# A change to a kernel

A Trainium2 kernel in Tile for eight cores. Each change is traced through the code before it is run; then its result is given, and at the end why.

## The inputs

From the reference program:

~~~python
kernel_name = 'mk_seq_postln_d1_jaxref_r8_73ab13'
~~~

The reference program's inputs, by name, type and shape, before any split over the cores:

~~~text
L0_attn_x: bfloat16 [2, 1024, 256]
L0_attn_qkv: bfloat16 [256, 768]
L0_attn_o_proj: bfloat16 [256, 256]
L0_attn_gamma: bfloat16 [256]
L0_attn_beta: bfloat16 [256]
L0_ffn_wq: bfloat16 [256, 2048]
L0_ffn_bq: bfloat16 [2048]
L0_ffn_wk: bfloat16 [256, 2048]
L0_ffn_bk: bfloat16 [2048]
L0_ffn_wv: bfloat16 [256, 2048]
L0_ffn_bv: bfloat16 [2048]
L0_ffn_wo: bfloat16 [2048, 256]
L0_ffn_bo: bfloat16 [256]
L0_ffn_ln1_w: bfloat16 [256]
L0_ffn_ln1_b: bfloat16 [256]
L0_ffn_ln2_w: bfloat16 [256]
L0_ffn_ln2_b: bfloat16 [256]
L0_ffn_w_gate: bfloat16 [256, 4]
L0_ffn_we1: bfloat16 [4, 256, 256]
L0_ffn_be1: bfloat16 [4, 256]
L0_ffn_we2: bfloat16 [4, 256, 256]
L0_ffn_be2: bfloat16 [4, 256]
~~~

## The kernel

This version passes the check below. Parts that the changes do not touch are left out, as marked.

~~~python
# ... lines 1 to 3 stand in the diff
import concourse.bass as bass
from concourse import mybir
from concourse.replica_groups import (
    PhysicalAddress,
    get_dma_mask_from_physical,
    logical_to_physical_core_id,
)
BF = mybir.dt.bfloat16
F16 = mybir.dt.float16
I32 = mybir.dt.int32
F32 = mybir.dt.float32
U32 = mybir.dt.uint32
ACT = mybir.ActivationFunctionType
ALU = mybir.AluOpType
AX = mybir.AxisListType
CHUNKS = ((0, 3), (3, 1))
# ... lines 20 to 22 left out
SCALE_B = 1.0 / math.sqrt(128.0)
NEG = -1.0e30
# ... lines 25 to 36 left out
def block_of(pos):
    return pos if pos < 4 else 11 - pos
def rope_tables():
    inv = 1.0 / 10000.0 ** (np.arange(0, 128, 2, dtype=np.float32) / 128.0)
    tok = np.concatenate([np.arange(block_of(p) * 128, block_of(p) * 128 + 128) for p in range(8)])
# ... lines 42 to 46 left out
def key_masks():
    m = np.zeros((4, 128, 8, 128), np.float32)
    t = np.arange(128)[:, None]
    q = np.arange(128)[None, :]
    tri = np.where(t <= q, 0.0, NEG)
    for j in range(4):
        for kb in range(8):
            own = j if kb < 4 else 7 - j
            m[j, :, kb, :] = 0.0 if kb < own else (tri if kb == own else NEG)
    return m.reshape(512, 1024).astype(ml_dtypes.bfloat16)
def send(cc, arm, sem, transfers, engines_each):
    base = arm.logical - arm.logical % 8
    entries = []
    for r, dst, src in transfers:
        phys = logical_to_physical_core_id(base + r, arm.node_id_4, trn_type="TRN2")
        entries.append((get_dma_mask_from_physical(arm.pa.phys, phys), PhysicalAddress.from_phys(phys), dst, src))
    taken, out = 0, []
    for mask, pa, dst, src in sorted(entries, key=lambda e: bin(e[0]).count("1")):
# ... lines 65 to 69 left out
        out.append(
# ... lines 71 to 77 left out
def kernel(tc, ins, outs):
# ... lines 79 to 81 left out
    PE, DVE, SC, GP = nc.tensor, nc.vector, nc.scalar, nc.gpsimd
# ... lines 83 to 93 left out
    ):
        def ps(shape, dtype=F32, name="ps"):
            return pa_.tile(shape, dtype, name=name, tag="ps")
        def po(shape, dtype=F32, name="po"):
            return po_.tile(shape, dtype, name=name, tag="po")
        def big(shape, dtype=F32, name="sT"):
            return pb.tile(shape, dtype, name=name, tag="sT")
# ... lines 101 to 119 left out
        xo = cp.tile([128, 2, 256], BF, name="xo")
# ... lines 121 to 124 left out
        mask = cp.tile([128, 8, 128], BF, name="mask")
# ... lines 126 to 128 left out
        wq = cp.tile([128, 2, 512], BF, name="wq")
        nc.sync.dma_start(out=wq[:], in_=g["ffn_wq"][:, :].rearrange("(k p) n -> p k n", p=128))
        wk = cp.tile([128, 2, 512], BF, name="wk")
        nc.sync.dma_start(out=wk[:], in_=g["ffn_wk"][:, :].rearrange("(k p) n -> p k n", p=128))
        cosT = cp.tile([128, 1024], F16, name="cosT")
        nc.sync.dma_start(out=cosT[:], in_=cos_d[:])
        nsin = cp.tile([128, 1024], F16, name="nsin")
        nc.sync.dma_start(out=nsin[0:64], in_=sin_d[64:128, :])
        nc.sync.dma_start(out=nsin[64:128], in_=sin_d[0:64, :])
        sinT = cp.tile([128, 1024], F16, name="sinT")
# ... lines 139 to 141 left out
        wv = cp.tile([128, 2, 512], BF, name="wv")
        nc.sync.dma_start(out=wv[:], in_=g["ffn_wv"][:, :].rearrange("(k p) n -> p k n", p=128))
        bv16 = colvec("ffn_bv", 4)
        bo_b = cp.tile([128, 256], BF, name="bo_b")
        nc.sync.dma_start(out=bo_b[:], in_=g["ffn_bo"][:].partition_broadcast(128))
        wo = cp.tile([128, 16, 256], BF, name="wo")
# ... lines 148 to 150 left out
        be1t = cp.tile([128, 4, 2], BF, name="be1t")
        nc.sync.dma_start(out=be1t[:], in_=g["ffn_be1"][:, :].rearrange("e (k p) -> p e k", p=128))
        be2 = cp.tile([4, 256], BF, name="be2")
        nc.sync.dma_start(out=be2[:], in_=g["ffn_be2"][:, :])
        wg = cp.tile([128, 2, 4], BF, name="wg")
        nc.sync.dma_start(out=wg[:], in_=g["ffn_w_gate"][:, :].rearrange("(k p) n -> p k n", p=128))
        we1 = cp.tile([128, 4, 2, 256], BF, name="we1")
        nc.sync.dma_start(out=we1[:], in_=g["ffn_we1"][:, :, :].rearrange("e (k p) n -> p e k n", p=128))
        we2 = cp.tile([128, 4, 2, 256], BF, name="we2")
        nc.sync.dma_start(out=we2[:], in_=g["ffn_we2"][:, :, :].rearrange("e (k p) n -> p e k n", p=128))
        ident = cp.tile([128, 128], BF, name="ident")
        GP.memset(ident[:], 1.0)
        GP.affine_select(out=ident[:], in_=ident[:], pattern=[[1, 128]], compare_op=ALU.is_equal, fill=0.0, base=0, channel_multiplier=-1)
        ident16 = cp.tile([128, 128], F16, name="ident16")
        GP.tensor_copy(out=ident16[:], in_=ident[:])
        tri = cp.tile([128, 128], F32, name="tri")
        GP.memset(tri[:], 0.0)
        GP.affine_select(out=tri[:], in_=tri[:], pattern=[[-1, 128]], compare_op=ALU.is_ge, fill=NEG, base=0, channel_multiplier=1)
        iot = cp.tile([128, 4], F32, name="iot")
        for e in range(4):
            GP.memset(iot[:, e : e + 1], float(e))
        ones_c = cp.tile([128, 1], BF, name="ones_c")
        GP.memset(ones_c[:], 1.0 / 64.0)
        mean_m = cp.tile([128, 128], F32, name="mean_m")
        GP.memset(mean_m[:], 1.0 / 128.0)
        eps_t = cp.tile([128, 1], F32, name="eps_t")
        GP.memset(eps_t[:], EPS)
        eps2_t = cp.tile([128, 1], F32, name="eps2_t")
        GP.memset(eps2_t[:], EPS * EPS)
        def preload(func, dep):
            w = sp.tile([128, 1], F32, name="warm")
            SC.activation(out=w[:], in_=dep, func=func, scale=0.0)
        preload(ACT.Sqrt, eps_t[:])
        zeros = cp.tile([128, 512], BF, name="zeros")
        DVE.memset(zeros[:], 0.0)
        def keep_warm(lhsT, rhs, n):
# ... lines 187 to 193 stand in the diff
            DVE.bn_aggr(out=mv, in_=st[:])
        def root(var, n, mul=1.0, eps=None):
            sd = sp.tile([128, 8], F32, name="sd")
            SC.activation(out=sd[:, 0:n], in_=var, func=ACT.Sqrt, scale=mul, bias=(eps or eps_t)[:])
            return sd
        def rsqrt_act(dst, var, n, mul=1.0, eps=None):
            sd = root(var, n, mul, eps)
            DVE.reciprocal(out=dst, in_=sd[:, 0:n])
            return sd
        wT = cp.tile([128, 3, 2, 256], F16, name="wT")
        for i in range(3):
            pw = ps([128, 2, 256], BF)
            for c in range(2):
                for k in range(2):
                    PE.transpose(pw[:, c, k * 128 : k * 128 + 128], wa[:, k, i * 256 + c * 128 : i * 256 + c * 128 + 128], ident[:])
            SC.copy(out=wT[:, i], in_=pw[:])
            if i == 1:
                M = cp.tile([128, 2, 256], F16, name="M")
                pM = ps([128, 2, 256])
                for d1 in range(2):
                    for c in range(2):
                        PE.matmul(pM[:, d1], lhsT=wT[:, 0, c, d1 * 128 : d1 * 128 + 128], rhs=wT[:, 1, c], start=c == 0, stop=c == 1)
                SC.copy(out=M[:], in_=pM[:])
# ... lines 217 to 223 left out
        zo = cp.tile([128, 2, 256], F16, name="zo")
        zoT = cp.tile([128, 2, 256], F16, name="zoT")
        ptz = [po([128, 256], F16) for _ in range(2)]
        if True:
            for b in range(2):
                DVE.tensor_scalar(out=zo[:, b], in0=xo[:, b], scalar1=mvo[:, b, 0:1], scalar2=ro[:, b : b + 1], op0=ALU.subtract, op1=ALU.mult)
                for k in range(2):
                    PE.transpose(ptz[k][:, b * 128 : b * 128 + 128], zo[:, b, k * 128 : k * 128 + 128], ident16[:])
            DVE.tensor_scalar(out=zoT[:, 0], in0=ptz[0][:], scalar1=gamA[:, 0:1], scalar2=betA[:, 0:1], op0=ALU.mult, op1=ALU.add)
            SC.activation(out=zoT[:, 1], in_=ptz[1][:], func=ACT.Identity, scale=gamA[:, 1:2], bias=betA[:, 1:2])
        q2 = cp.tile([128, 2, 256], F16, name="q2A")
        for d in range(2):
            pq2 = po([128, 256])
            for k in range(2):
                PE.matmul(pq2[:], lhsT=M[:, k, d * 128 : d * 128 + 128], rhs=zoT[:, k], start=k == 0, stop=k == 1)
            SC.copy(out=q2[:, d], in_=pq2[:])
        mvk = cp.tile([128, 8, 2], F32, name="mvk")
        rk = cp.tile([128, 8], F32, name="rk")
        zk = cp.tile([128, 8, 256], F16, name="zk")
        zT = cp.tile([128, 2, 1024], F16, name="zT")
        for hf in range(2):
            pzt = [ps([128, 512], F16) for _ in range(2)]
            for tt in range(hf * 4, hf * 4 + 4, 2):
                for t in range(tt, tt + 2):
                    stats(mvk[:, t], xk[:, t])
                sd = rsqrt_act(rk[:, tt : tt + 2], mvk[:, tt : tt + 2, 1], 2)
                if tt == 6:
                    preload(ACT.Exp, sd[:, 0:1])
                for t in range(tt, tt + 2):
                    DVE.tensor_scalar(out=zk[:, t], in0=xk[:, t], scalar1=mvk[:, t, 0:1], scalar2=rk[:, t : t + 1], op0=ALU.subtract, op1=ALU.mult)
                    for d in range(2):
                        PE.transpose(pzt[d][:, (t % 4) * 128 : (t % 4) * 128 + 128], zk[:, t, d * 128 : d * 128 + 128], ident16[:])
            SC.activation(out=zT[:, 0, hf * 512 : hf * 512 + 512], in_=pzt[0][:], func=ACT.Identity, scale=gamA[:, 0:1], bias=betA[:, 0:1])
            DVE.tensor_scalar(out=zT[:, 1, hf * 512 : hf * 512 + 512], in0=pzt[1][:], scalar1=gamA[:, 1:2], scalar2=betA[:, 1:2], op0=ALU.mult, op1=ALU.add)
        wvo = cp.tile([128, 2, 256], F16, name="wvo")
        pw = ps([128, 2, 256])
# ... lines 260 to 269 left out
        DVE.tensor_copy(out=betB[:], in_=pbv[:].unsqueeze(2).to_broadcast([128, 2, 128]))
# ... lines 271 to 282 left out
        rl_all = rl_chk[:, 0:32].rearrange("p (h q) -> p h q", h=4)
# ... lines 284 to 287 left out
        hsend = [cp.tile([128, 2, 128], F16, name=f"hsend{b}") for b in range(2)]
        x1 = cp.tile([128, 2, 256], F32, name="x1")
        x1b = cp.tile([128, 2, 256], F32, name="x1b")
        def scores_A_fast():
            for part in range(2):
                sT = big([128, 1024])
                n = 256 if part == 0 else 128
                for i in range(4):
                    kb = part * 4 + i
                    c = sT[:, i * n : i * n + n]
                    for d in range(2):
                        PE.matmul(c, lhsT=zT[:, d, kb * 128 : kb * 128 + 128], rhs=q2[:, d, 256 - n : 256], start=d == 0, stop=False, skip_group_check=True)
                    PE.matmul(sT[:, i * n : i * n + 128], lhsT=ident[:], rhs=mask[:, kb], start=False, stop=True, skip_group_check=True)
                SC.activation(out=pTA[:, part * 8 : part * 8 + 4 * n // 128].rearrange("p a b -> p (a b)"), in_=sT[:, 0 : 4 * n], func=ACT.Exp, scale=1.0 / 16.0)
            preload(ACT.Sqrt, sT[:, 511:512])
        def stage_A():
            uP = [po([128, 256]) for _ in range(2)]
            for d in range(2):
                for kb in range(8):
                    if kb < 4:
                        PE.matmul(uP[d][:], lhsT=zk[:, kb, d * 128 : d * 128 + 128], rhs=pTA[:, 2 * kb : 2 * kb + 2].rearrange("p a b -> p (a b)"), start=kb == 0, stop=False, skip_group_check=True)
                    else:
                        PE.matmul(uP[d][:, 128:256], lhsT=zk[:, kb, d * 128 : d * 128 + 128], rhs=pTA[:, 4 + kb], start=False, stop=kb == 7, skip_group_check=True)
            DVE.tensor_scalar(out=uT[:, 0], in0=uP[0][:], scalar1=1.0 / 64.0, scalar2=None, op0=ALU.mult)
            SC.activation(out=uT[:, 1], in_=uP[1][:], func=ACT.Copy, scale=1.0 / 64.0)
            lP = ps([128, 2])
            for kb in range(4):
                PE.matmul(lP[:, 0:1], lhsT=pTA[:, 2 * kb], rhs=ones_c[:], start=kb == 0, stop=kb == 3)
            for kb in range(8):
                PE.matmul(lP[:, 1:2], lhsT=pTA[:, 2 * kb + 1 if kb < 4 else 4 + kb], rhs=ones_c[:], start=kb == 0, stop=kb == 7)
            DVE.reciprocal(out=rlA, in_=lP[:])
            pys = [po([128, 256]) for _ in range(2)]
            for b in range(2):
                py = pys[b]
                for d in range(2):
                    PE.matmul(py[:], lhsT=uT[:, d, b * 128 : b * 128 + 128], rhs=wvo[:, d], start=d == 0, stop=d == 1)
            for b in range(2):
                py = pys[b]
                DVE.scalar_tensor_tensor(out=u[:, b], in0=py[:], scalar=rlA[:, b : b + 1], in1=x2[:, b], op0=ALU.mult, op1=ALU.add)
                stats(mvu[:, b], u[:, b])
                rsqrt_act(ru[:, 0, b : b + 1], mvu[:, b : b + 1, 1], 1, mul=1.0 + EPS, eps=eps2_t)
                DVE.tensor_scalar(out=z1[:, b], in0=u[:, b], scalar1=mvu[:, b, 0:1], scalar2=ru[:, 0, b : b + 1], op0=ALU.subtract, op1=ALU.mult)
                pz = [ps([128, 128], F16) for _ in range(2)]
                for k in range(2):
                    PE.transpose(pz[k][:], z1[:, b, k * 128 : k * 128 + 128], ident16[:])
                SC.activation(out=hsend[b][:, 0], in_=pz[0][:], func=ACT.Identity, scale=ln1w[:, 0:1], bias=ln1b[:, 0:1])
                DVE.tensor_scalar(out=hsend[b][:, 1], in0=pz[1][:], scalar1=ln1w[:, 1:2], scalar2=ln1b[:, 1:2], op0=ALU.mult, op1=ALU.add)
        hT = [cp.tile([128, 4, 2, 128], F16, name=f"hT{b}") for b in range(2)]
        osend = [cp.tile([128, 4, n, 2, 128], F16, name=f"osend{c}") for c, (_, n) in enumerate(CHUNKS)]
        orecv = [cp.tile([128, 4, n, 2, 128], F16, name=f"orecv{c}") for c, (_, n) in enumerate(CHUNKS)]
        def exchange(stream, dst, src):
            with tc.collective(replica_groups=GROUPS, shared_outs=[dst[:]], sems=1, stream=stream) as cc:
                for arm in tc.SwitchCoreId([mybir.EngineType.Pool], n=N_ARMS):
# ... lines 341 to 343 left out
        def gather_h(stream):
            for b in range(2):
                exchange(f"{stream}{b}", hT[b], lambda r: hsend[b][:])
        def swap_heads(stream, c):
            exchange(f"{stream}{c}", orecv[c], lambda r: osend[c][:, r])
        def residual():
            rsqrt_act(ru[:, 1], mvu[:, :, 1], 2)
            preload(ACT.Exp, hsend[1][:, 0, 0:1])
            for b in range(2):
                DVE.tensor_scalar(out=x1[:, b], in0=u[:, b], scalar1=mvu[:, b, 0:1], scalar2=ru[:, 1, b : b + 1], op0=ALU.subtract, op1=ALU.mult)
                DVE.tensor_tensor(out=x1b[:, b], in0=x1[:, b], in1=bo_b[:], op=ALU.add)
        V = cp.tile([128, 8, 4, 129], F16, name="V")
# ... lines 356 to 457 stand in the diff
        hn = cp.tile([128, 2, 256], F16, name="hn")
        hnT = cp.tile([128, 2, 2, 128], F16, name="hnT")
        xh = cp.tile([128, 2, 256], F32, name="xh")
        comb = cp.tile([128, 2, 4], F32, name="comb")
        comb16 = cp.tile([128, 2, 4], F16, name="comb16")
        combT = cp.tile([4, 2, 128], F16, name="combT")
        hm = cp.tile([128, 4, 2, 256], F16, name="hm")
        ysend = [cp.tile([128, 256], BF, name=f"ysend{b}") for b in range(2)]
        mvy = cp.tile([128, 2, 2], F32, name="mvy")
        ry = cp.tile([128, 2], F32, name="ry")
        acc = cp.tile([128, 2, 256], F32, name="acc")
        oh = cp.tile([128, 2, 2, 4], F32, name="oh")
# ... lines 470 to 484 stand in the diff
            i8 = sp.tile([128, 2, 8], U32, name="i8")
            tg = sp.tile([128, 2, 4], F32, name="tg")
            th4 = sp.tile([128, 2, 4], F32, name="th4")
            den = sp.tile([128, 2, 4], F32, name="den")
            e4 = sp.tile([128, 2, 4], F32, name="e4")
            es = sp.tile([128, 2], F32, name="es")
# ... lines 491 to 502 stand in the diff
            def expert_in(e, i):
                ph = big([128, 256])
                for k in range(2):
                    PE.matmul(ph[:], lhsT=we1[:, e, k, i * 128 : i * 128 + 128], rhs=hnT[:, k].rearrange("p a b -> p (a b)"), start=k == 0, stop=k == 1)
                SC.activation(out=hm[:, e, i], in_=ph[:], func=ACT.Gelu, bias=be1[:, e, i : i + 1])
            def expert_out(e):
                for b in range(2):
                    for i in range(2):
                        PE.matmul(py[b][e // 2][:, e % 2], lhsT=hm[:, e, i, b * 128 : b * 128 + 128], rhs=we2[:, e, i], start=i == 0, stop=i == 1)
            def mix(b, e):
                DVE.scalar_tensor_tensor(out=acc[:, b], in0=py[b][1][:, e - 2], scalar=comb[:, b, e : e + 1], in1=(xh if e == 2 else acc)[:, b], op0=ALU.mult, op1=ALU.add)
            DVE.tensor_tensor(out=hB[:, 0], in0=pas[0][:], in1=x1b[:, 0], op=ALU.add)
            DVE.memset(g8[:], -3.0e38)
            DVE.bn_stats(out=sth[0][:], in_=hB[:, 0])
            DVE.tensor_tensor(out=hB[:, 1], in0=pas[1][:], in1=x1b[:, 1], op=ALU.add)
# ... lines 518 to 529 stand in the diff
            for b in range(2):
                GP.tensor_tensor(out=xh[:, b], in0=x1[:, b], in1=hB[:, b], op=ALU.add)
            pg = po([128, 2, 4])
            for b in range(2):
                for k in range(2):
                    PE.matmul(pg[:, b], lhsT=hnT[:, k, b], rhs=wg[:, k], start=k == 0, stop=k == 1)
            DVE.tensor_copy(out=g8[:, :, 0:4], in_=pg[:])
            py = [[t([128, 2, 256]) for _ in range(2)] for t in (ps, po)]
            for b in range(2):
                DVE.max(out=v8[:, b], in_=g8[:, b])
            DVE.tensor_tensor(out=tg[:], in0=v8[:, :, 0:4], in1=v8[:, :, 0:1].to_broadcast([128, 2, 4]), op=ALU.subtract)
            expert_in(0, 0)
            expert_in(0, 1)
            SC.activation(out=th4[:], in_=tg[:], func=ACT.Tanh, scale=0.5)
            for b in range(2):
                DVE.max_index(out=i8[:, b], in_max=v8[:, b], in_values=g8[:, b])
            DVE.tensor_scalar(out=den[:], in0=th4[:], scalar1=-1.0, scalar2=1.0, op0=ALU.mult, op1=ALU.add)
            DVE.tensor_copy(out=fi[:], in_=i8[:, :, 0:2])
            DVE.reciprocal(out=den[:], in_=den[:])
            DVE.scalar_tensor_tensor(out=e4[:], in0=th4[:], scalar=1.0, in1=den[:], op0=ALU.add, op1=ALU.mult)
# ... lines 550 to 552 left out
            def hot(b, k):
                DVE.tensor_scalar(out=oh[:, k, b], in0=iot[:], scalar1=fi[:, b, k : k + 1], scalar2=0.5, op0=ALU.is_equal, op1=ALU.mult)
            hot(0, 0)
            DVE.tensor_reduce(out=es[:], in_=e4[:], axis=AX.X, op=ALU.add)
            hot(0, 1)
            DVE.reciprocal(out=es[:], in_=es[:])
            DVE.scalar_tensor_tensor(out=df[:], in0=e4[:, :, 1], scalar=-1.0, in1=es[:], op0=ALU.add, op1=ALU.mult)
# ... lines 560 to 562 left out
            SC.activation(out=th[:], in_=df[:], func=ACT.Tanh, scale=-0.5)
            DVE.tensor_tensor(out=half_sum[:], in0=oh[:, 0], in1=oh[:, 1], op=ALU.add)
            DVE.tensor_tensor(out=half_dif[:], in0=oh[:, 0], in1=oh[:, 1], op=ALU.subtract)
            expert_in(2, 1)
            expert_out(1)
            expert_in(3, 0)
            expert_in(3, 1)
            expert_out(2)
            for to in (comb, comb16):
                for b in range(2):
                    DVE.scalar_tensor_tensor(out=to[:, b], in0=half_dif[:, b], scalar=th[:, b : b + 1], in1=half_sum[:, b], op0=ALU.mult, op1=ALU.add)
            pcT = big([4, 2, 128], F16)
# ... lines 575 to 583 stand in the diff
            preload(ACT.Sqrt, part[:, 1, 1, 0:1])
            pm = [big([128, 256]) for _ in range(2)]
            for b in range(2):
                PE.matmul(pm[b][:], lhsT=combT[:, b], rhs=be2[:], start=True, stop=False)
                for e in range(2):
# ... lines 589 to 594 stand in the diff
            DVE.tensor_tensor(out=acc[:, 0], in0=pm[0][:], in1=acc[:, 0], op=ALU.add)
            DVE.tensor_tensor(out=acc[:, 1], in0=pm[1][:], in1=acc[:, 1], op=ALU.add)
            DVE.bn_stats(out=sty[0][:], in_=acc[:, 0])
            DVE.bn_stats(out=sty[1][:], in_=acc[:, 1])
            sdy = []
            for b in range(2):
                DVE.bn_aggr(out=mvy[:, b], in_=sty[b][:])
                sdy.append(root(mvy[:, b : b + 1, 1], 1))
            for b in range(2):
                DVE.reciprocal(out=ry[:, b : b + 1], in_=sdy[b][:, 0:1])
                DVE.tensor_scalar(out=ysend[b][:], in0=acc[:, b], scalar1=mvy[:, b, 0:1], scalar2=ry[:, b : b + 1], op0=ALU.subtract, op1=ALU.mult)
        def scores_A_safe():
            for b in range(2):
                nk = 4 + 4 * b
                sT = big([128, 1024])
                for half in range(1 + b):
                    c = sT[:, half * 512 : half * 512 + 512]
                    for d in range(2):
                        PE.matmul(c, lhsT=q2[:, d, b * 128 : b * 128 + 128], rhs=zT[:, d, half * 512 : half * 512 + 512], start=d == 0, stop=False, skip_group_check=True)
                    if half == b:
                        for i in range(4):
                            PE.matmul(c[:, i * 128 : i * 128 + 128], lhsT=mask[:, half * 4 + i], rhs=ident[:], start=False, stop=True, skip_group_check=True)
                probs_safe(sT, [(0, nk * 128)], 1.0 / 16.0, {kb: (pTA[:, (2 * kb + b) if kb < 4 else 4 + kb]) for kb in range(nk)})
        def probs_safe(s, ranges, scale, dst):
            m2 = sp.tile([128, 2], F32, name="m2")
            for i, (lo, hi) in enumerate(ranges):
                DVE.tensor_reduce(out=m2[:, i : i + 1], in_=s[:, lo:hi], axis=AX.X, op=ALU.max)
            if len(ranges) == 2:
                DVE.tensor_tensor(out=m2[:, 0:1], in0=m2[:, 0:1], in1=m2[:, 1:2], op=ALU.max)
            DVE.tensor_scalar(out=m2[:, 1:2], in0=m2[:, 0:1], scalar1=-scale, scalar2=None, op0=ALU.mult)
            pr = wp.tile([128, 1024], BF, name="pt0", bufs=2)
            for lo, hi in ranges:
                SC.activation(out=pr[:, lo:hi], in_=s[:, lo:hi], func=ACT.Exp, scale=scale, bias=m2[:, 1:2])
            for kb, to in dst.items():
                tp = po([128, 128], BF)
                PE.transpose(tp[:], pr[:, kb * 128 : kb * 128 + 128], ident[:])
                DVE.tensor_copy(out=to, in_=tp[:])
        def head_safe(h):
            qh, kh = rt["q", h], rt["k", h]
            P = {}
            for qp in range(8):
                ranges = [(0, (qp + 1) * 128)] if qp < 4 else [(0, 512), (qp * 128, 1024)]
                keys = [kp for kp in range(8) if block_of(kp) <= block_of(qp)]
                sT = big([128, 1024])
                for half in range(2 if qp >= 4 else 1):
                    PE.matmul(sT[:, half * 512 : half * 512 + 512], lhsT=qh[:, qp * 128 : qp * 128 + 128], rhs=kh[:, half * 512 : half * 512 + 512], start=True, stop=True)
                DVE.tensor_tensor(out=sT[:, qp * 128 : qp * 128 + 128], in0=sT[:, qp * 128 : qp * 128 + 128], in1=tri[:], op=ALU.add)
                pq = wp.tile([128, 1024], BF, name=f"pt{1 + qp % 5}", bufs=2)
                for kp in keys:
                    P[kp, qp] = pq[:, kp * 128 : kp * 128 + 128]
                probs_safe(sT, ranges, SCALE_B, {kp: P[kp, qp] for kp in keys})
                if qp % 4 == 3:
                    weighted(h, P, qp // 4)
        scores_A_fast()
        stage_A()
        gather_h("ag")
        residual()
        bq, bk, bv = f32("bq", bq16), f32("bk", bk16), f32("bv", bv16)
        ln2w, ln2b, be1 = f32("ln2w", ln2w16), f32("ln2b", ln2b16), f32("be1", be1t)
        fin = [cp.tile([128, 8, 256], BF, name=f"fin{b}") for b in range(2)]
# ... lines 655 to 679 stand in the diff
            DVE.scalar_tensor_tensor(out=okc[:, cs], in0=rl_chk[:, cs], scalar=hi, in1=okc[:, cs], op0=ALU.is_le, op1=ALU.mult)
        okm = cp.tile([128, 1], F32, name="okm")
        DVE.tensor_reduce(out=okm[:], in_=okc[:], axis=AX.X, op=ALU.min)
        okall = cp.tile([128, 8, 1], F32, name="okall")
        with tc.collective(replica_groups=GROUPS, shared_outs=[okall[:]], sems=1, stream="flag") as cc:
            cc.remote_dma_broadcast_einops(okall[:], okm[:], remote_sem=cc.sems[0], repeat="R p f -> S p R f")
            cc.wait_inc(cc.sems[0], 16, acquire=[okall[:]])
        okr = cp.tile([128, 1], F32, name="okr")
# ... lines 688 to 698 stand in the diff
            for b in range(2):
                with tc.collective(replica_groups=GROUPS, shared_outs=[fin[b][:]], sems=1, stream=f"{stream}{b}") as cc:
                    for arm in tc.SwitchCoreId([mybir.EngineType.Pool], n=N_ARMS):
                        rank = arm.logical % 8
                        r = rank % 4
                        slot = rank // 4 * 4 + (r if b == 0 else 3 - r)
                        send(cc, arm, cc.sems[0], [(0, fin[b][:, slot], ysend[b][:])], 8)
                        if rank == 0:
                            cc.wait_inc(cc.sems[0], 64, acquire=[fin[b][:]])
                for bb in range(2):
                    (nc.sync, nc.scalar)[bb].dma_start(out=orr[:, bb, 4 * b : 4 * b + 4], in_=fin[b][:, 4 * bb : 4 * bb + 4])
        with tc.If(okv > 0) as cmp:
            deliver("fin")
        with cmp.Else():
            scores_A_safe()
# ... lines 714 to 722 stand in the diff
            stage_C()
            deliver("fin_safe")
~~~

## The check

Each version is built for the chip and then run in the instruction-level simulator with its race detector on. The run must end, and the outputs must be finite and agree with the reference within bounds. A version can fail by a data race, a semaphore race, a deadlock, NaN or inf, wrong values, a read of memory that it has not written, or a refusal by the build. The simulator fills memory that was never written with NaN and refuses most reads of bytes that still belong to an earlier tile. Tile gives a tile its slot at its first write; tiles of one tag take their slots in the order in which the code first writes them, while other ready work may be reordered; a deadlock over slots is found when the kernel is built. The race detector takes semaphore waits and drains, with what follows from them, as order. Queue order serves between TensorE's matmuls and transposes, except in the row-tile case below; on another engine it does not order a compute instruction's write after an earlier compute instruction's read, whatever the distance. It also counts as data races, when nothing orders them, two engines on one PSUM bank and 32-partition quadrant, reads included; two matmuls from different row tiles of one tiling mode into one bank and quadrant; and two Pool instructions in which different Q7 cores both read or both write the same 16 partitions, the cores being counted from each operand's start partition. A wait on an engine's compute instruction covers its earlier compute instructions. Most reads of SBUF or PSUM bytes last written under another tensor's name are refused, padding included.

## Change 1, to the kernel above

~~~diff
--- before.py
+++ after.py
@@ -1,3 +1,4 @@
+import contextlib
 import math
 import ml_dtypes
 import numpy as np
@@ -187,7 +188,9 @@
             t = big([128, 1024])
             for _ in range(n):
                 PE.matmul(t[:, 0 : rhs.shape[-1]], lhsT=lhsT, rhs=rhs, start=True, stop=True)
-        keep_warm(zeros[:, 0:128], zeros[:], 10)
+        def fill(n):
+            keep_warm(zeros[:, 0:128], zeros[:], n)
+        fill(10)
         def stats(mv, src):
             st = sp.tile([128, 6], F32, name="st")
             DVE.bn_stats(out=st[:], in_=src)
@@ -356,102 +359,111 @@
         GP.memset(V[:, :, :, 128:129], 1.0)
         qk = [cp.tile([128, 2, 1024], F16, name=f"qk{h}") for h in range(4)]
         rt = {(nm, h): qk[h][:, i] for h in range(4) for i, nm in enumerate("qk")}
-        def values():
-            for pos in range(8):
-                pvv = ps([128, 4, 128])
+        def value_block(pos, n, tile, copy):
+            for i in range(n):
                 for k in range(2):
-                    PE.matmul(pvv[:].rearrange("p a b -> p (a b)"), lhsT=hT[pos // 4][:, pos % 4, k], rhs=wv[:, k], start=k == 0, stop=k == 1)
-                (SC.copy if pos % 2 else DVE.tensor_copy)(out=V[:, pos, :, 0:128], in_=pvv[:])
-        def project(h, direct=False, Ts=(0, 1)):
-            for T in Ts:
-                qf = wp.tile([128, 2, 512], F16, name="qf")
-                for i, (w, bias) in enumerate(((wq, bq), (wk, bk))):
-                    pq = ps([128, 512])
-                    for k in range(2):
-                        PE.matmul(pq[:], lhsT=w[:, k, h * 128 : h * 128 + 128], rhs=hT[T][:, :, k], start=k == 0, stop=k == 1)
-                    SC.activation(out=qf[:, i], in_=pq[:], func=ACT.Identity, bias=bias[:, h : h + 1])
-                cs = slice(T * 512, T * 512 + 512)
+                    PE.matmul(tile[:, i * 512 : i * 512 + 512], lhsT=hT[pos // 4][:, (pos + i) % 4, k], rhs=wv[:, k], start=k == 0, stop=k == 1)
+            copy(out=V[:, pos : pos + n, :, 0:128], in_=tile[:, 0 : n * 512].rearrange("p (n a b) -> p n a b", n=n, a=4))
+        def project(h, T, swap=True):
+            qf = wp.tile([128, 2, 512], F16, name="qf")
+            for i, (w, bias) in enumerate(((wq, bq), (wk, bk))):
+                pq = ps([128, 512])
+                for k in range(2):
+                    PE.matmul(pq[:], lhsT=w[:, k, h * 128 : h * 128 + 128], rhs=hT[T][:, :, k], start=k == 0, stop=k == 1)
+                SC.activation(out=qf[:, i], in_=pq[:], func=ACT.Identity, bias=bias[:, h : h + 1])
+            qs = None
+            if swap:
+                qs = wp.tile([128, 2, 512], F16, name="qs")
+                nc.sync.dma_start(out=qs[0:64], in_=qf[64:128])
+                nc.sync.dma_start(out=qs[64:128], in_=qf[0:64])
+            return qf, qs
+        def rope_cos(T, qf):
+            t1 = wp.tile([128, 2, 512], F16, name="t1")
+            DVE.tensor_tensor(out=t1[:], in0=qf[:], in1=cosT[:, T * 512 : T * 512 + 512].unsqueeze(1).to_broadcast([128, 2, 512]), op=ALU.mult)
+            return t1
+        def rope_sin(h, T, qf, qs, t1):
+            cs = slice(T * 512, T * 512 + 512)
+            us = wp.tile([128, 2, 512], F16, name="us")
+            if qs is None:
                 sin_b = sinT[:, cs].unsqueeze(1).to_broadcast([128, 2, 512])
-                us = wp.tile([128, 2, 512], F16, name="us")
-                if direct:
-                    DVE.tensor_tensor(out=us[0:64], in0=qf[64:128], in1=sin_b[64:128], op=ALU.mult)
-                    DVE.tensor_tensor(out=us[64:128], in0=qf[0:64], in1=sin_b[0:64], op=ALU.mult)
-                else:
-                    qs = wp.tile([128, 2, 512], F16, name="qs")
-                    nc.sync.dma_start(out=qs[0:64], in_=qf[64:128])
-                    nc.sync.dma_start(out=qs[64:128], in_=qf[0:64])
-                    DVE.tensor_tensor(out=us[:], in0=qs[:], in1=nsin[:, cs].unsqueeze(1).to_broadcast([128, 2, 512]), op=ALU.mult)
-                t1 = wp.tile([128, 2, 512], F16, name="t1")
-                DVE.tensor_tensor(out=t1[:], in0=qf[:], in1=cosT[:, cs].unsqueeze(1).to_broadcast([128, 2, 512]), op=ALU.mult)
-                DVE.tensor_tensor(out=qk[h][:, :, cs], in0=t1[:], in1=us[:], op=ALU.add)
-        def prepare(h):
-            qh, kh = rt["q", h], rt["k", h]
-            sN = (po if h == 0 else ps)([128, 128])
-            PE.matmul(sN[:], lhsT=qh[:, 0:128], rhs=kh[:, 0:128], start=True, stop=True)
+                DVE.tensor_tensor(out=us[0:64], in0=qf[64:128], in1=sin_b[64:128], op=ALU.mult)
+                DVE.tensor_tensor(out=us[64:128], in0=qf[0:64], in1=sin_b[0:64], op=ALU.mult)
+            else:
+                DVE.tensor_tensor(out=us[:], in0=qs[:], in1=nsin[:, cs].unsqueeze(1).to_broadcast([128, 2, 512]), op=ALU.mult)
+            DVE.tensor_tensor(out=qk[h][:, :, cs], in0=t1[:], in1=us[:], op=ALU.add)
+        def rope(h, T, qf, qs):
+            rope_sin(h, T, qf, qs, rope_cos(T, qf))
+        def corner(h, bank):
+            PE.matmul(bank[:, 0:128], lhsT=rt["q", h][:, 0:128], rhs=rt["k", h][:, 0:128], start=True, stop=True)
+            return bank[:, 0:128]
+        def shift(sN, pC):
+            mx = sp.tile([128, 2], F32, name="mx")
+            DVE.tensor_reduce(out=mx[:, 1:2], in_=sN, axis=AX.X, op=ALU.max)
             sm0 = wp.tile([128, 128], F32, name="sm0")
-            DVE.tensor_tensor(out=sm0[:], in0=sN[:], in1=tri[:], op=ALU.add)
-            mx = sp.tile([128, 2], F32, name="mx")
-            DVE.tensor_reduce(out=mx[:, 1:2], in_=sN[:], axis=AX.X, op=ALU.max)
+            DVE.tensor_tensor(out=sm0[:], in0=sN, in1=tri[:], op=ALU.add)
+            PE.matmul(pC, lhsT=mean_m[:], rhs=mx[:, 1:2], start=True, stop=True)
             DVE.tensor_reduce(out=mx[:, 0:1], in_=sm0[:], axis=AX.X, op=ALU.max)
-            pC = (po if h == 0 else ps)([128, 1])
-            PE.matmul(pC[:], lhsT=mean_m[:], rhs=mx[:, 1:2], start=True, stop=True)
             nb = sp.tile([128, 2], F32, name="nb")
-            DVE.tensor_scalar(out=nb[:, 1:2], in0=pC[:], scalar1=-SCALE_B, scalar2=-10.0, op0=ALU.mult, op1=ALU.add)
+            DVE.tensor_scalar(out=nb[:, 1:2], in0=pC, scalar1=-SCALE_B, scalar2=-10.0, op0=ALU.mult, op1=ALU.add)
             DVE.tensor_scalar(out=nb[:, 0:1], in0=mx[:, 0:1], scalar1=-SCALE_B, scalar2=None, op0=ALU.mult)
+            return sm0, nb
+        def first_probs(sm0, nb):
             p0 = wp.tile([128, 128], BF, name="p0")
             SC.activation(out=p0[:], in_=sm0[:], func=ACT.Exp, scale=SCALE_B, bias=nb[:, 0:1])
-            pp0 = (po if h == 0 else ps)([128, 128], BF)
-            PE.transpose(pp0[:], p0[:], ident[:])
+            return p0
+        def first_block(h, p0, cols):
+            pp0 = cols.bitcast(BF)
+            PE.transpose(pp0, p0[:], ident[:])
             p0T = wp.tile([128, 128], BF, name="p0T")
-            DVE.tensor_copy(out=p0T[:], in_=pp0[:])
-            return nb, p0T
-        def probs_fast(h, nb, p0T):
+            DVE.tensor_copy(out=p0T[:], in_=pp0)
+            P[h][0, 0] = p0T[:]
+        groups = [
+            [(0, 1, 3), (1, 1, 3)],
+            [(2, 2, 2), (3, 3, 1)],
+            [(0, 4, 4), (1, 4, 4)],
+            [(2, 4, 4), (3, 4, 4)],
+            [(4, 4, 1), (5, 4, 2)],
+            [(7, 4, 4), (6, 4, 3)],
+        ]
+        def probs(h, gi, nb):
             qh, kh = rt["q", h], rt["k", h]
-            P = {}
-            groups = [
-                [(0, 1, 3), (1, 1, 3)],
-                [(2, 2, 2), (3, 3, 1)],
-                [(0, 4, 4), (1, 4, 4)],
-                [(2, 4, 4), (3, 4, 4)],
-                [(4, 4, 1), (5, 4, 2)],
-                [(7, 4, 4), (6, 4, 3)],
-            ]
-            for gi, items in enumerate(groups):
-                sT = big([128, 1024])
-                pt = wp.tile([128, 1024], BF, name=f"pt{gi}", bufs=2)
-                c0 = col = 128 if gi == 0 else 0
-                for kp, q0, n in items:
-                    PE.matmul(sT[:, col : col + n * 128], lhsT=kh[:, kp * 128 : kp * 128 + 128], rhs=qh[:, q0 * 128 : (q0 + n) * 128], start=True, stop=True)
-                    for i in range(n):
-                        P[kp, q0 + i] = pt[:, col + i * 128 : col + i * 128 + 128]
-                    col += n * 128
-                SC.activation(out=pt[:, c0:col], in_=sT[:, c0:col], func=ACT.Exp, scale=SCALE_B, bias=nb[:, 1:2])
-                for kp, q0, n in items:
-                    if q0 <= kp < q0 + n:
-                        blk = P[kp, kp]
-                        GP.affine_select(out=blk, in_=blk, pattern=[[1, 128]], compare_op=ALU.is_ge, fill=0.0, base=0, channel_multiplier=-1)
-            P[0, 0] = p0T[:]
-            if h == 3:
-                preload(ACT.Sqrt, sT[:, 0:1])
-            return P
-        def weighted(h, P, only=None):
-            for T in range(2) if only is None else [only]:
-                for half in range(2):
-                    q0 = T * 4 + half * 2
-                    bank = po([128, 512])
-                    pO = bank[:, 0:258].rearrange("p (a b) -> p a b", a=2)
-                    poT = bank[:, 258:386].bitcast(F16).rearrange("p (a b) -> p a b", a=2)
-                    for i in range(2):
-                        qp = q0 + i
-                        keys = [kp for kp in range(8) if block_of(kp) <= block_of(qp)]
-                        for n, kp in enumerate(keys):
-                            PE.matmul(pO[:, i], lhsT=P[kp, qp], rhs=V[:, kp, h], start=n == 0, stop=n == len(keys) - 1)
-                    DVE.reciprocal(out=rl_all[:, h, q0 : q0 + 2], in_=pO[:, :, 128])
-                    o = wp.tile([128, 2, 128], F16, name="o")
-                    DVE.tensor_tensor(out=o[:], in0=pO[:, :, 0:128], in1=rl_all[:, h, q0 : q0 + 2].unsqueeze(2).to_broadcast([128, 2, 128]), op=ALU.mult)
-                    for i in range(2):
-                        PE.transpose(poT[:, i], o[:, i], ident16[:])
-                    DVE.tensor_scalar(out=osend[h // 3][:, half * 2 : half * 2 + 2, h % 3, T], in0=poT, scalar1=bv[:, h : h + 1], scalar2=None, op0=ALU.add)
+            sT = big([128, 1024])
+            pt = wp.tile([128, 1024], BF, name=f"pt{gi}", bufs=2)
+            c0 = col = 128 if gi == 0 else 0
+            for kp, q0, n in groups[gi]:
+                PE.matmul(sT[:, col : col + n * 128], lhsT=kh[:, kp * 128 : kp * 128 + 128], rhs=qh[:, q0 * 128 : (q0 + n) * 128], start=True, stop=True)
+                for i in range(n):
+                    P[h][kp, q0 + i] = pt[:, col + i * 128 : col + i * 128 + 128]
+                col += n * 128
+            SC.activation(out=pt[:, c0:col], in_=sT[:, c0:col], func=ACT.Exp, scale=SCALE_B, bias=nb[:, 1:2])
+            for kp, q0, n in groups[gi]:
+                if q0 <= kp < q0 + n:
+                    blk = P[h][kp, kp]
+                    GP.affine_select(out=blk, in_=blk, pattern=[[1, 128]], compare_op=ALU.is_ge, fill=0.0, base=0, channel_multiplier=-1)
+            return pt
+        def gather_pv(h, P, q0, bank, among=range(8), which=(0, 1)):
+            pO = bank[:, 0:258].rearrange("p (a b) -> p a b", a=2)
+            for i in which:
+                keys = [kp for kp in range(8) if block_of(kp) <= block_of(q0 + i)]
+                for kp in keys:
+                    if kp in among:
+                        PE.matmul(pO[:, i], lhsT=P[kp, q0 + i], rhs=V[:, kp, h], start=kp == keys[0], stop=kp == keys[-1], skip_group_check=True)
+        def divide(h, q0, bank):
+            pO = bank[:, 0:258].rearrange("p (a b) -> p a b", a=2)
+            DVE.reciprocal(out=rl_all[:, h, q0 : q0 + 2], in_=pO[:, :, 128])
+            o = wp.tile([128, 2, 128], F16, name="o")
+            DVE.tensor_tensor(out=o[:], in0=pO[:, :, 0:128], in1=rl_all[:, h, q0 : q0 + 2].unsqueeze(2).to_broadcast([128, 2, 128]), op=ALU.mult)
+            return o
+        def turn(h, q0, bank, o):
+            poT = bank[:, 258:386].bitcast(F16).rearrange("p (a b) -> p a b", a=2)
+            for i in range(2):
+                PE.transpose(poT[:, i], o[:, i], ident16[:])
+            DVE.tensor_scalar(out=osend[h // 3][:, q0 % 4 : q0 % 4 + 2, h % 3, q0 // 4], in0=poT, scalar1=bv[:, h : h + 1], scalar2=None, op0=ALU.add)
+        def weighted(h, P, T):
+            for q0 in (T * 4, T * 4 + 2):
+                bank = po([128, 512])
+                gather_pv(h, P, q0, bank)
+                turn(h, q0, bank, divide(h, q0, bank))
         hB = cp.tile([128, 2, 256], F32, name="hB")
         mvh = cp.tile([128, 2, 2], F32, name="mvh")
         rh = cp.tile([128, 2], F32, name="rh")
@@ -470,15 +482,18 @@
         half_sum = cp.tile([128, 2, 4], F32, name="half_sum")
         half_dif = cp.tile([128, 2, 4], F32, name="half_dif")
         part = cp.tile([128, 2, 2, 256], F16, name="part")
-        def stage_C(mid=None):
+        def stage_C(mid=()):
+            mid = iter(mid)
+            step = lambda: next(mid, None)
             pas = [ps([128, 256]) for _ in range(2)]
             for c, (h0, n) in enumerate(CHUNKS):
                 if c == 1:
-                    keep_warm(zeros[:, 0:128], zeros[:], 4)
+                    fill(2)
                 for b in range(2):
                     for s in range(4):
                         for i in range(n):
                             PE.matmul(pas[b][:], lhsT=orecv[c][:, s, i, b], rhs=wo[:, 4 * s + h0 + i], start=c + s + i == 0, stop=c == 1 and s == 3)
+            fill(4)
             sth = [sp.tile([128, 6], F32, name="st") for _ in range(2)]
             g8 = sp.tile([128, 2, 8], F32, name="g8")
             v8 = sp.tile([128, 2, 8], F32, name="v8")
@@ -491,12 +506,13 @@
             df = sp.tile([128, 2], F32, name="df")
             th = sp.tile([128, 2], F32, name="th")
             fi = sp.tile([128, 2, 2], F32, name="fi")
-            def center(b, sd):
+            def center(b, sd, n):
                 DVE.reciprocal(out=rh[:, b : b + 1], in_=sd[:, 0:1])
                 DVE.tensor_scalar(out=hn[:, b], in0=hB[:, b], scalar1=mvh[:, b, 0:1], scalar2=rh[:, b : b + 1], op0=ALU.subtract, op1=ALU.mult)
                 phn = ps([128, 2, 128], F16)
                 for k in range(2):
                     PE.transpose(phn[:, k], hn[:, b, k * 128 : k * 128 + 128], ident16[:])
+                fill(n)
                 return phn
             def affine(b, k, phn):
                 DVE.tensor_scalar(out=hnT[:, k, b], in0=phn[:, k], scalar1=ln2w[:, k : k + 1], scalar2=ln2b[:, k : k + 1], op0=ALU.mult, op1=ALU.add)
@@ -518,12 +534,12 @@
             DVE.bn_aggr(out=mvh[:, 0], in_=sth[0][:])
             sd0 = root(mvh[:, 0:1, 1], 1)
             DVE.bn_stats(out=sth[1][:], in_=hB[:, 1])
-            ph0 = center(0, sd0)
+            ph0 = center(0, sd0, 2)
             DVE.bn_aggr(out=mvh[:, 1], in_=sth[1][:])
             sd1 = root(mvh[:, 1:2, 1], 1)
             preload(ACT.Gelu, sd1[:, 0:1])
             affine(0, 0, ph0)
-            ph1 = center(1, sd1)
+            ph1 = center(1, sd1, 1)
             affine(0, 1, ph0)
             affine(1, 0, ph1)
             affine(1, 1, ph1)
@@ -575,9 +591,9 @@
             for b in range(2):
                 PE.transpose(pcT[:, b], comb16[:, b], ident16[:])
             DVE.tensor_copy(out=combT[:], in_=pcT[:])
-            if mid is not None:
-                mid()
+            step()
             expert_out(3)
+            step()
             for b in range(2):
                 for e in range(2):
                     SC.activation(out=part[:, b, e], in_=py[b][0][:, e], func=ACT.Copy, scale=comb[:, b, e : e + 1])
@@ -589,6 +605,7 @@
                     PE.matmul(pm[b][:], lhsT=ident16[:], rhs=part[:, b, e], start=False, stop=e == 1)
             mix(0, 2)
             mix(1, 2)
+            step()
             mix(0, 3)
             mix(1, 3)
             sty = [sp.tile([128, 6], F32, name="st") for _ in range(2)]
@@ -655,25 +672,111 @@
         for b in range(2):
             GP.memset(fin[b][:], 0.0)
         keep_warm(hsend[0][:, 0], hsend[0][:].rearrange("p a b -> p (a b)"), 12)
-        prep, P = {}, {}
-        project(0, direct=True, Ts=(0,))
-        prep[0] = prepare(0)
-        project(0, direct=True, Ts=(1,))
-        P[0] = probs_fast(0, *prep[0])
-        project(1)
-        values()
-        project(2)
-        prep[1] = prepare(1)
-        for h in range(4):
-            if h < 3:
-                P[h + 1] = probs_fast(h + 1, *prep[h + 1])
-            if h == 0:
-                project(3)
-            if h < 2:
-                prep[h + 2] = prepare(h + 2)
-            weighted(h, P[h])
-            if h >= 2:
-                swap_heads("a2a", h - 2)
+        P = [{} for _ in range(4)]
+        hand = contextlib.ExitStack()
+        hand.enter_context(tc.manual_schedule(engines={mybir.EngineType.PE, mybir.EngineType.Activation, mybir.EngineType.DVE}))
+        f00 = project(0, 0, swap=False)
+        f01 = project(0, 1, swap=False)
+        v01 = big([128, 1024])
+        f10 = project(1, 0)
+        f11 = project(1, 1)
+        value_block(0, 2, v01, SC.copy)
+        rope(0, 0, *f00)
+        c01 = rope_cos(1, f01[0])
+        bank0, bank1 = po([128, 512]), po([128, 512])
+        sm0, nb = shift(corner(0, bank0), bank1[:, 0:1])
+        probs(0, 0, nb)
+        probs(0, 1, nb)
+        p0 = first_probs(sm0, nb)
+        rope_sin(0, 1, *f01, c01)
+        value_block(2, 1, ps([128, 512]), SC.copy)
+        first_block(0, p0, bank0[:, 192:256])
+        probs(0, 2, nb)
+        value_block(3, 1, ps([128, 512]), SC.copy)
+        rope(1, 0, *f10)
+        probs(0, 3, nb)
+        bank0 = ps([128, 512])
+        sm1, nb1 = shift(corner(1, bank0), bank0[:, 128:129])
+        value_block(4, 1, ps([128, 512]), SC.copy)
+        probs(0, 4, nb)
+        p1 = first_probs(sm1, nb1)
+        value_block(6, 1, po([128, 512]), DVE.tensor_copy)
+        value_block(5, 1, po([128, 512]), SC.copy)
+        rope(1, 1, *f11)
+        probs(0, 5, nb)
+        first_block(1, p1, bank0[:, 192:256])
+        value_block(7, 1, po([128, 512]), DVE.tensor_copy)
+        f0 = project(2, 0)
+        def step(h, nb, f0):
+            m = h + 2
+            ahead = m < 4
+            banks, os = {}, {}
+            def pv(i):
+                banks[i] = po([128, 512])
+                gather_pv(h, P[h], 2 * i, banks[i])
+            def dv(i):
+                os[i] = divide(h, 2 * i, banks[i])
+            def tp(i):
+                turn(h, 2 * i, banks[i], os[i])
+            nxt, f2 = None, None
+            probs(h + 1, 0, nb)
+            probs(h + 1, 1, nb)
+            if ahead:
+                t0 = rope_cos(0, f0[0])
+                f1 = project(m, 1)
+            pv(0)
+            pv(1)
+            dv(0)
+            dv(1)
+            probs(h + 1, 2, nb)
+            tp(0)
+            probs(h + 1, 3, nb)
+            tp(1)
+            if ahead:
+                rope_sin(m, 0, *f0, t0)
+            probs(h + 1, 4, nb)
+            pv(2)
+            if ahead:
+                t1 = rope_cos(1, f1[0])
+                bank = ps([128, 512])
+                sN = corner(m, bank)
+            pt = probs(h + 1, 5, nb)
+            if ahead:
+                nxt = shift(sN, bank[:, 128:129])
+                p0 = first_probs(*nxt)
+            else:
+                preload(ACT.Sqrt, pt[:, 0:1])
+            dv(2)
+            pv(3)
+            tp(2)
+            if ahead:
+                rope_sin(m, 1, *f1, t1)
+                if m < 3:
+                    f2 = project(m + 1, 0)
+            dv(3)
+            if ahead:
+                first_block(m, p0, banks[3][:, 386:450])
+            tp(3)
+            return nxt and nxt[1], f2
+        for h in range(3):
+            nb1, f0 = step(h, nb1, f0)
+        swap_heads("a2a", 0)
+        banks = [t([128, 512]) for t in (ps, ps, po, po)]
+        os = []
+        for i in range(2):
+            gather_pv(3, P[3], 2 * i, banks[i])
+            os.append(divide(3, 2 * i, banks[i]))
+        for i in range(2, 4):
+            gather_pv(3, P[3], 2 * i, banks[i], range(6), (0,))
+        for i in range(2):
+            turn(3, 2 * i, banks[i], os[i])
+        for i in range(2, 4):
+            gather_pv(3, P[3], 2 * i, banks[i], (6, 7), (0,))
+            gather_pv(3, P[3], 2 * i, banks[i], range(8), (1,))
+            os.append(divide(3, 2 * i, banks[i]))
+        for i in range(2, 4):
+            turn(3, 2 * i, banks[i], os[i])
+        swap_heads("a2a", 1)
         okc = cp.tile([128, 34], F32, name="okc")
         for cs, lo, hi in ((slice(32, 34), 1.0e-3, 1.0e4), (slice(0, 32), 1.0e-30, 1.0e30)):
             DVE.tensor_scalar(out=okc[:, cs], in0=rl_chk[:, cs], scalar1=lo, scalar2=None, op0=ALU.is_ge)
@@ -688,11 +791,14 @@
         flag_t = cp.tile([1, 1], I32, name="flag_t")
         def flag():
             DVE.tensor_reduce(out=okr[:], in_=okall[:].rearrange("p a b -> p (a b)"), axis=AX.X, op=ALU.min)
+            yield
             pfl = big([128, 1])
             PE.matmul(pfl[:], lhsT=mean_m[:], rhs=okr[:], start=True, stop=True)
+            yield
             DVE.tensor_scalar(out=flag_t[:], in0=pfl[0:1, :], scalar1=1.0 - 1.0 / 256.0, scalar2=None, op0=ALU.is_gt)
-        with tc.manual_schedule(engines={mybir.EngineType.PE, mybir.EngineType.Activation, mybir.EngineType.DVE}):
-            stage_C(flag)
+            yield
+        stage_C(flag())
+        hand.close()
         okv = nc.values_load(flag_t[:], min_val=0, max_val=1)
         orr = out[:, :, :].rearrange("b (n p) d -> p b n d", p=128)
         def deliver(stream):
@@ -714,9 +820,11 @@
             stage_A()
             gather_h("ag_safe")
             residual()
-            values()
+            for pos in range(8):
+                value_block(pos, 1, ps([128, 512]), SC.copy)
             for h in range(4):
-                project(h)
+                for T in range(2):
+                    rope(h, T, *project(h, T))
                 head_safe(h)
             for c in range(2):
                 swap_heads("a2a_safe", c)
~~~

### Trace

1. The hunks, in order:
   - `import contextlib`.
   - `fill(n)` wraps `keep_warm` (tag "sT").
   - `values`, `project`, `prepare`, `probs_fast` and `weighted` are split into `value_block`, `project`/`rope_cos`/`rope_sin`, `corner`/`shift`, `first_probs`/`first_block`, `probs`, and `gather_pv`/`divide`/`turn`. These use tags "ps", "po", "sT", wp's "qf", "qs", "t1", "us", "sm0", "p0", "p0T", "o" and pt0 to pt5, and sp's "mx" and "nb".
   - `stage_C` takes an iterator, cuts the warm-up at `c == 1` from 4 to 2, adds fills of 4, 2 and 1, and steps the flag in three places.
   - The main sequence is hand ordered inside `manual_schedule`, which now spans all of stage B, both `swap_heads` calls, the flag collective and stage C.
   - `flag` becomes a generator with three yields.
   - The safe branch calls `value_block` and `rope`.

2. Values. `value_block(0, 2, v01, SC.copy)` writes columns 0:512 and 512:1024, one bank per matmul, from `hT[0][:, 0]` and `hT[0][:, 1]`. The copy is [128,2,4,128] on both sides and reads two banks in one instruction, which the Trainium skill's Advanced Engine Details allow. The other calls cover 2, 3, 4, 6, 5 and 7, so all eight positions of V are written before `step(0, …)`. The ones column comes from the unchanged `GP.memset(V[:, :, :, 128:129], 1.0)`.

3. Is every rope half written before its use? `corner(0)` reads columns 0:128, after `rope(0, 0, *f00)`. Groups 0 and 1 stay within positions 0 to 3. Group 2 takes q 4 to 7 and follows `rope_sin(0, 1, *f01, c01)`. For m=2, `rope_sin(m, 0…)` precedes `corner(m, bank)`, and `rope_sin(m, 1…)` ends before the next step's `probs(h + 1, 2, nb)`. For m=3, `f2` stays None and step 2 has `ahead` false, so nothing unpacks None.

4. P entries. `P[0][0, 0]` and `P[1][0, 0]` are set before step 0, and 2 and 3 in steps 0 and 1. Each pt tag has two slots: heads h and h+1. In step 1, `probs(2, 0)` takes head 0's slot, whose last reader was `pv(3)` of step 0, earlier in PE order. The safe branch hands `weighted` its own dict, indexed the same way.

5. PSUM bits in shared banks. A 2-byte transpose clears the whole bank's bits, as the Trainium skill's PSUM page says, so an open accumulation beside one would be lost. `first_block(m, p0, banks[3][:, 386:450])` follows `pv(3)`, both of whose groups are closed. Columns 386:450 miss 0:258 and 258:386. In the tail, `turn` works in banks 0 and 1 while banks 2 and 3 hold open groups; each is its own [128,512] bank.
   For q0=4, position 4 is block 7, so the keys are 0..7: `range(6)` gives 0 to 5 (start at 0), and `(6, 7)` stops at 7. For q0=6, block 5, the keys are 0,1,2,3,6,7: start at 0, stop at 7. The second column's start comes only after the first column closed. Sums stay intact.

6. Bank sharing between engines. In `shift` for head 1, DVE reads `bank0[:, 0:128]` twice, and then PE writes column 128 of the same bank. It is one tile, so Tile's bank tracking orders PE after both reads. `first_block` against `dv(3)`'s reads is the same case and is ordered the same way.

7. Slots of "ps", "po" and "sT". The pool sizes are in left-out lines. `py` holds two ps and two po while `pm` holds two big tiles of two banks each, which makes eight banks: sizes 2, 2, 2.
   - ps: blocks 2 and 3, then head 1's bank after block 2's copy, then block 4 after block 3's copy. `project(2, 0)` needs block 4's slot and then head 1's, which frees at the p0T copy; that transpose is earlier in PE order.
   - po: `pv(2)` needs banks[0], freed by `tp(0)`, and `pv(3)` needs banks[1], freed by `tp(1)`; both come earlier.
   - sT: each is freed by its Exp, and v01 by its copy.

8. Flag in stage C. Does `pfl` starve `pm`? `pfl` takes one sT slot, `pm[0]` the other, and `pm[1]` must wait for DVE's `flag_t` read, written later in the code. On DVE only `mix(0, 2)` and `mix(1, 2)` stand before it. They read `py[b][1]`, `xh` and `comb`, complete after `expert_out(2)` and the comb work, and nothing of `pm`. PE stalls, DVE moves on, and the slot frees. There is no cycle when the manual order is kept per engine. All three `yield`s are reached, so `flag_t` is written before `values_load`.

9. wp and sp slots. `f00`, `f01`, `f10` and `f11` are four qf tiles; wp's size is not printed. With two slots, f10 waits for `rope(0, 0)`. f11 waits for `rope_sin(0, 1)`, which waits on DVE's `shift`, hence on PE's corner. PE's f11 matmuls need only f10's ps slots, so PE reaches the corner and no cycle forms. With one slot it would lock, but nothing printed says one.
   In sp, nb and nb1 overlap up to `probs(0, 5, nb)`. `sty[0]` and `sty[1]` already needed two slots of sp under manual order, so two exist.

10. Engine order across queues. The ACT order is four projections, the v01 copy, Exp 0 and 1, p0, block 2's copy, Exp 2, block 3's copy, Exp 3, block 4's copy, Exp 4, p1, block 5's copy, Exp 5. Each waits only on PE or DVE work whose own inputs lie earlier. In step, `tp(0)` on PE waits for `dv(0)` on DVE, which waits for `pv(0)`.

11. Collectives. `swap_heads("a2a", 0)` follows step 2, whose `tp(3)` writes the last of heads 0 to 2 in `osend[0]`. Head 3 lives in `osend[1]`, so no send is overwritten. Pool's selects precede the wait, and every core has the same order. Pool is not among the manual engines. Whether the builder minds `SwitchCoreId` inside that context is not shown and is not counted as a fault.

12. Operands. `pp0` is 64 fp32 columns viewed as 128 bf16, the transpose's input dtype. `preload(ACT.Sqrt, pt[:, 0:1])` reads group 5, which starts at column 0, so the byte is written. The stage C fills each take a fresh sT tile and stay outside `pas`'s banks.

13. No fault stands. The riskiest new access is `pm[1]`'s slot behind `pfl`, closed by the third `step()`, whose DVE predecessors need nothing from `pm`. Next is the four-deep qf, closed by `rope_sin(0, 1, *f01, c01)` being independent of ACT's later work. The forecast is a pass, with slot deadlock as the remaining risk.

Verdict before the run: it passes the check (chance of passing: 73 in 100).

### Result

The version passed the check.

## Why change 1 passed

A near version deadlocked:

~~~text
concourse.bass_interp.DeadlockException: Deadlock detected!
Tile sT_2433 (needed by I-2434, InstMatmult from kernel.py::772) is waiting for a slot of tag 'sT' (without tag= or offset=, a tile's tag is its name) of pool 'pb' (bufs=2); all of that tag's slots are held by sT_2422, sT_2423.
If the tiles on a line above must be live at the same time, raise bufs= for their tag or give some of them another tag.
Core 0, ins I-2435, InstTensorScalarPtr from kernel.py::773 deadlocked waiting for instruction I-2434, InstMatmult from kernel.py::772 to complete in instruction I-2435
[cut]
~~~

From that version to this one (the hunks that bear on the fault; 5 others are left out):

~~~diff
--- before.py
+++ after.py
@@ -482,5 +483,7 @@
         half_dif = cp.tile([128, 2, 4], F32, name="half_dif")
         part = cp.tile([128, 2, 2, 256], F16, name="part")
-        def stage_C(mid=None):
+        def stage_C(mid=()):
+            mid = iter(mid)
+            step = lambda: next(mid, None)
             pas = [ps([128, 256]) for _ in range(2)]
             for c, (h0, n) in enumerate(CHUNKS):
@@ -589,5 +592,7 @@
                 PE.transpose(pcT[:, b], comb16[:, b], ident16[:])
             DVE.tensor_copy(out=combT[:], in_=pcT[:])
+            step()
             expert_out(3)
+            step()
             for b in range(2):
                 for e in range(2):
@@ -601,6 +606,5 @@
             mix(0, 2)
             mix(1, 2)
-            if mid is not None:
-                mid()
+            step()
             mix(0, 3)
             mix(1, 3)
@@ -769,8 +792,11 @@
         def flag():
             DVE.tensor_reduce(out=okr[:], in_=okall[:].rearrange("p a b -> p (a b)"), axis=AX.X, op=ALU.min)
+            yield
             pfl = big([128, 1])
             PE.matmul(pfl[:], lhsT=mean_m[:], rhs=okr[:], start=True, stop=True)
+            yield
             DVE.tensor_scalar(out=flag_t[:], in0=pfl[0:1, :], scalar1=1.0 - 1.0 / 256.0, scalar2=None, op0=ALU.is_gt)
-        stage_C(flag)
+            yield
+        stage_C(flag())
         hand.close()
         okv = nc.values_load(flag_t[:], min_val=0, max_val=1)
~~~

The place most easily broken is the flag's PSUM tile inside `stage_C`. Tag 'sT' of pool 'pb' has bufs=2, by the message, and under `tc.manual_schedule` DVE keeps the written order.

In the near version `mid()` ran the whole flag after `mix(0, 2)` and `mix(1, 2)`. Both `pm` tiles, sT_2422 and sT_2423, already held the two slots: the nine numbers between them and sT_2433 fit the six `pm` matmuls, the two mixes and the flag's reduce. `pfl`, sT_2433, needed a third for its matmul I-2434, line 772 by the hunk header. I-2435, the `flag_t` comparison on line 773, waited for that matmul. The `acc` additions that read and release `pm` stood behind it on DVE, so nothing could move.

This version makes `flag` a generator. The `step()` after `expert_out(3)` issues the `pfl` matmul before `pm` is first written, when the older sT tiles are released by work written earlier. `pfl` takes one slot and `pm[0]` the other. `pm[1]` waits for the `flag_t` read at the third `step()`, before which DVE has only `mix(0, 2)` and `mix(1, 2)`; neither reads `pm`.

The rule is from the message and Tile's slot order: a tile must not need a slot whose release sits, on an ordered engine, behind its own reader. The build found the deadlock, so no program reached a chip.

The trace in hindsight. The forecast was right. Step 8 decided it: it followed the slots of `pfl` and `pm` and their readers on DVE, and rightly found no cycle.

Step 4 is false at "whose last reader was `pv(3)` of step 0": `probs(2, 0)` reuses pt0, group 0, which holds only positions 1 to 3; `pv(1)` reads it last. Harmless.

Step 8's mixes "complete after `expert_out(2)` and the comb work" is false: `py[b][1]` is one 2 KiB bank that `expert_out(3)` also writes, so they wait for that too. It precedes `pm` on PE, so no cycle arises.

Steps 7, 9 and 11 rested on left-out pool sizes and collective lines. The message confirms two slots for 'sT'; the pass shows the build found no slot deadlock, the wp question included, and accepted the collectives inside the manual order.

To carry over. When a helper with its own PSUM tile is placed inside a manually ordered stage, count the tag's slots at that tile's first write, and, if none is free, check that at least one holder's last reader does not stand behind the new tile's reader on an ordered engine.
